# A change to a kernel

A Trainium2 kernel in raw Bass. Each change is traced through the code before it is run; then its result is given, and at the end why.

## The inputs

From the reference program:

~~~python
kernel_name = 'mk_prb_d2_jaxref_r8_4517a7'
~~~

The reference program's inputs, by name, type and shape:

~~~text
L0_attn_h: float32 [16, 256, 128]
L0_attn_Wqvk: float32 [128, 384]
L0_attn_Wo: float32 [128, 128]
L0_ffn_router_w: float32 [8, 128]
L0_ffn_router_b: float32 [8]
L0_ffn_W: float32 [8, 128, 256]
L0_ffn_V: float32 [8, 128, 256]
L0_ffn_W_out: float32 [8, 256, 128]
L1_attn_Wq: float32 [8, 16, 16]
L1_attn_Wk: float32 [8, 16, 16]
L1_attn_Wv: float32 [8, 16, 16]
L1_attn_W1: float32 [128, 128]
L1_attn_W2: float32 [128, 128]
L1_attn_gn_w: float32 [128]
L1_attn_gn_b: float32 [128]
L1_ffn_Wr: float32 [128, 8]
L1_ffn_br: float32 [8]
L1_ffn_W1: float32 [8, 128, 512]
L1_ffn_b1: float32 [8, 512]
L1_ffn_W2: float32 [8, 512, 128]
L1_ffn_b2: float32 [8, 128]
~~~

## The kernel

This version passes the check below. Parts that the changes do not touch are left out, as marked.

~~~python
from contextlib import ExitStack
import concourse.bass as bass
from concourse import mybir
F32 = mybir.dt.float32
F32R = mybir.dt.float32r
BF16 = mybir.dt.bfloat16
U32 = mybir.dt.uint32
ALU = mybir.AluOpType
ACT = mybir.ActivationFunctionType
AX = mybir.AxisListType
ds = bass.ds
P = 128
B, S, D = 16, 256, 128
N = B * S
NT = N // P
TB = S // P
EPS = 1e-5
H0, HD0 = 16, 8
# ... lines 19 to 26 left out
CLEARS = 8
# ... lines 28 to 31 left out
GH = 4
G0 = B * H0 // GH
G1 = B * H1 // GH
MIDDLE = 39
GPB0 = H0 // GH
RING = 8
# ... lines 38 to 41 left out
FIND = 21
# ... lines 43 to 50 left out
SLOT_ROWS = 64
# ... lines 52 to 61 left out
def build(nc, a, out):
    ctx = ExitStack()
    with ctx:
        def sb(name, shape, dt=F32, where=ctx):
            return where.enter_context(nc.sbuf_tensor(name, shape, dt))
# ... lines 67 to 72 left out
        ident = sb("ident", [P, P])
# ... lines 74 to 79 left out
        before = sb("before", [P, P], BF16)
# ... lines 81 to 98 left out
        era = ExitStack()
        w1_raw = sb("w1_raw", [P, 2 * P + PROJ1], where=era)
        y_top = sb("y_top", [P, NT, D], where=era)
        v_all = sb("v_all", [P, NT, H0 + 1, HD0], where=era)
# ... lines 103 to 133 left out
        act_s = sb("act_s", [P, 2, FH0], where=era)
        act_t = sb("act_t", [P, 2, FH0], where=era)
        act_g = sb("act_g", [P, 2, 2, FH0], where=era)
# ... lines 137 to 143 stand in the diff
        k_st = sb("k_st", [P, PAIRS, GH, S], BF16, where=era)
        qk_p = sb("qk_p", [P, 4, PARTS0, S], BF16, where=era)
        qk_rest = sb("qk_rest", [P, 2, 2, S], where=era)
# ... lines 147 to 150 left out
        with ExitStack() as part:
            stats1 = sb("stats1", [P, NT, 6], where=part)
            o_ring = sb("o_ring", [P, 2, S], where=part)
# ... lines 154 to 158 left out
        era = ExitStack()
# ... lines 160 to 197 left out
        ps = ctx.enter_context(nc.psum_tensor("ps", [P, 8, 512], F32))
        x_in = [sem(f"x_in{c}") for c in range(len(ARRIVE) - 1)]
        w_in, late_in, experts_in = sem("w_in"), sem("late_in"), sem("experts_in")
        zeroed = sem("zeroed")
# ... lines 202 to 218 left out
        early_done, early_max, late_done, late_max = (sem(n) for n in ("early_done", "early_max", "late_done", "late_max"))
        early_left, st_right = sem("early_left"), sem("st_right")
        mtr_done, mneg_done = sem("mtr_done"), sem("mneg_done")
        mrow_in = [sem(f"mrow_in{r}") for r in range(4)]
        early_cut, late_cut = sem("early_cut"), sem("late_cut")
        st_done, exp_done, pv_done, o_evac = sem("st_done"), sem("exp_done"), sem("pv_done"), sem("o_evac")
        o_turned, wv_put, wv_mm = sem("o_turned"), sem("wv_put"), sem("wv_mm")
        inverted = sem("inverted")
        v_here = sem("v_here")
        rden_done = sem("rden_done")
        wvn_done, wo_mm, at_put, x_attn, x1_done = (sem(n) for n in ("wvn_done", "wo_mm", "at_put", "x_attn", "x1_done"))
# ... lines 230 to 257 left out
        def num(g): return g[0] * RING + g[1]
        def div(g, by): return g[0] * (RING // by) + g[1] // by
        def plus(g, k): return g[0], g[1] + k
        def at(g, size): return g[1] % size
        def known(g): return isinstance(g[0], int)
        def run_groups(slot, middle=None, tail=0):
            for n in range(G0 + tail):
# ... lines 265 to 268 left out
            for s in range(B + 1 + TAIL1):
                step(s)
        def pair_added(b):
            return BRING + 2 + 6 * b // 5
        def pair_counted(b):
            return BRING + 4 + 6 * b // 5 if b <= 12 else 4 * b + 10 - (b == B - 1)
        def heads_turned(b, t):
            return 4 * b + 8 + (t if b < B - 2 else 0)
        def attention_added(b):
            return 4 * b + 10 if b < B - 1 else LAST
        def half_ring(g, after):
            return (g[1] - after) // 2 % 2
        def past(g, n):
            return not known(g) or num(g) >= n
        def due(g, after):
            if (g[1] - after) % 2 or not past(g, after) or known(g) and num(g) - after >= 2 * B:
                return None
            return div(plus(g, -after), 2)
        def within(g, total):
            return not known(g) or num(g) < total
# ... lines 289 to 321 left out
        LAST = G0 + TAIL0 - 1
# ... lines 323 to 327 left out
        def ps_qk(u): return ps[:, 4 * u + 1, :]
        def ps_v(u): return ps[:, 4 * u + 3, 0:TB * (D + E)].rearrange("p (t c) -> p t c", t=TB)
        def ps_s(c): return ps[:, c, :]
        def ps_st(c): return ps[:, 3 + c, :]
        def ahead_of_all(g): return known(g) and num(g) == 1
        ps_o = ps[:, 6, 0:S]
        ps_m = ps[0:2 * GH, 6, S:S + P]
        def ps_heads(t): return ps[:, 6, 2 * S - (t + 1) * P:2 * S - t * P]
        ps_tok = ps[:, 7, 0:S]
        ps_at0 = ps[:, 7, S:2 * S]
        ps_slots = ps[0:SLOT_ROWS, 7, S:S + 2 * SLOT_TILES]
        def ps_count(n): return ps[:, 7, n * S:(n + 1) * S]
        by_expert = [P, NT, E]
# ... lines 341 to 344 left out
        def _(sp):
# ... lines 346 to 373 left out
            sp.wait_ge(zeroed, 2)
            for u in range(2):
                sp.dma_start(k_st[u * HALF + R0:u * HALF + R0 + 1, :, :, :].rearrange("o r n t -> o (r n t)").rearrange("o (n t) -> o n t", t=P),
                             ones_h[0:PAIRS * GH * S // P, :]).then_inc(ones_row, 16)
            expert_weights = ((w_up, "w_up"), (w_dn, "w_dn"))
            def load_expert(which, e):
                w, name = expert_weights[which]
                sp.dma_start(w[:, ds(e, 1), :, :], a[name][:, ds(e, 1), :, :]).then_inc(experts_in, 16)
# ... lines 382 to 389 left out
            def move_max(g):
                r = at(g, RING)
                sp.wait_ge(mneg_done, num(g) + 1)
# ... lines 393 to 398 left out
            def clear(c):
                rows = y_tok.rearrange("(p r) d -> p (r d)", p=P).rearrange("p (c n k) -> p c n k", c=CLEARS, k=512)
                sp.dma_start(rows[:, c], zero[:, :].unsqueeze(1).broadcast_to([P, 2 * N * D // P // CLEARS // 512, 512])).then_inc(cleared, 16)
            def bring_experts(k, brought):
                sp.wait_ge(y_out, SLOTS // P * 16)
                for c, y in enumerate((y_top, y_more)):
                    sp.dma_start(y[:, ds(k * (NT // 8), NT // 8), :],
                                 y_tok[ds(k * (N // 8) + c * N, N // 8)].rearrange("(t p) d -> p t d", p=P)).then_inc(brought, 16)
            def slot(g):
# ... lines 408 to 417 left out
                if num(g) == 2 * E + 1:
                    sp.wait_ge(zeroed, 6)
# ... lines 420 to 426 left out
                if g[1] % 2 == 1 and within(plus(g, 7), G0):
                    far = plus(g, 7)
                    sp.wait_ge(st_done, num(g) + 1)
                    if at(far, GPB0) == 0:
                        wait_stored(div(far, GPB0))
# ... lines 432 to 436 left out
            def load_raw(name, e, u):
                sp.dma_start(w_raw[:, u, :], a[name][:, ds(e, 1), :].rearrange("p o f -> p (o f)")).then_inc(raw_in[u], 16)
            def load_first(e):
                sp.dma_start(w1_first[:, :], a["w1_first"][:, ds(e, 1), :].rearrange("p o f -> p (o f)")).then_inc(first_in, 16)
# ... lines 441 to 458 left out
            def load_gate(j, e):
                sp.dma_start(gate_b[:, e, :], gate_rows[e:e + 1, ds(j * BLK, BLK)].broadcast_to([P, BLK])).then_inc(gate_in[e], 16)
            def store(j):
                sp.wait_ge(x2_done, j + 1)
                sp.dma_start(out[ds(j * BLK, BLK)].rearrange("(t p) d -> p t d", p=P), x[:, ds(j * TPB, TPB), :]).then_inc(out_done, 16)
# ... lines 464 to 483 left out
        def _(pool):
# ... lines 485 to 488 left out
            nc.gpsimd.memset(eps[:, :], EPS).then_inc(zeroed, 1)
            nc.gpsimd.memset(ones_h[:, :], 1.0).then_inc(zeroed, 1)
# ... lines 491 to 498 stand in the diff
            def middle_parts(b, v):
                pool.wait_ge(qk_res, b + 1 + CREDIT)
# ... lines 501 to 504 left out
            def add_router_bias():
                pool.wait_ge(late_in, LATE_IN * 16)
                pool.wait_ge(v_put, B + CREDIT)
                nc.gpsimd.tensor_tensor(logits0[:, :, :], v_all[:, :, H0, :], rb0[:, :].unsqueeze(1).broadcast_to(by_expert), ALU.add).then_inc(route_p, 1)
            add_router_bias()
# ... lines 510 to 517 stand in the diff
            def weigh_best(c):
                pool.wait_ge(route_d, c + 1)
                nc.gpsimd.tensor_tensor(r_a[:, 1, :, :], r_a[:, 0, :, :], rank_e[:, :].unsqueeze(1).broadcast_to(by_expert), ALU.mult)\
# ... lines 521 to 529 left out
            def place_choices():
                pool.wait_ge(route_p, 5)
                both = [P, 2, NT, E]
                nc.gpsimd.tensor_tensor(r_a[:, :, :, :], picked[:, :, :, :], rank[:, :, :].unsqueeze(1).broadcast_to(both), ALU.mult).then_inc(route_p, 1)
# ... lines 534 to 539 left out
            def add_experts(b):
                pool.wait_ge(gathered[b // 2 % 2], b // 4 * 32 + 32)
                if b <= 12:
                    pool.wait_ge(x_attn, b + 1)
# ... lines 544 to 559 left out
            def slot(g):
# ... lines 561 to 574 left out
                if g[1] % GPB0 == 2 and past(g, GPB0 + 2) and within(plus(g, GPB0 - 2), G0):
                    pool.wait_ge(pv_done, num(g) - 2)
# ... lines 577 to 607 left out
            def step(b):
# ... lines 609 to 612 left out
                if b >= 1:
                    pool.wait_ge(z_a, b)
                    tiles = z[:, (b - 1) % 2, :, :]
                    nc.gpsimd.tensor_tensor(tiles, tiles, gn_w[:, :].unsqueeze(1).broadcast_to([P, TB, D]), ALU.mult).then_inc(z_b, 1)
# ... lines 617 to 629 left out
            for b in range(B + 1):
# ... lines 631 to 633 left out
                for k in ((0,), (1,), (2, 3), (4,), (5, 6), (7,))[b - 8] if 8 <= b < 14 else ():
                    pool.wait_ge(gates_done, k + 1)
                    tiles = slice(k * (NT // PARTS), (k + 1) * (NT // PARTS))
                    nc.gpsimd.tensor_tensor(order[:, tiles, :, :], order[:, tiles, :, :],
                                            p1[:, tiles, :].unsqueeze(2).broadcast_to([P, NT // PARTS, E, E]), ALU.mult).then_inc(gates_done, 1)
# ... lines 639 to 658 left out
        def _(act):
# ... lines 660 to 671 left out
            def parts0(b, v):
# ... lines 673 to 677 left out
                nc.scalar.activation(qk_p[:, v, 1:7:5, :], ps_qk(u).rearrange("p (c t) -> p c t", c=2), ACT.Copy).then_inc(qk_hi, 1)
                act.wait_ge(v_mm, b + 1 + CREDIT)
                nc.scalar.activation(v_all[:, ds(b * TB, TB), :, :].rearrange("p t h d -> p t (h d)"),
                                     ps_v(u), ACT.Copy).then_inc(v_put, 1)
                if more(b, 3):
                    normalise0(b + 3, (v + 3) % 4)
            act.wait_ge(zeroed, 1)
# ... lines 685 to 692 left out
            nc.scalar.activation(warm[:, :], eps[:, :], ACT.Exp)
            def negate_max(g):
                act.wait_ge(mtr_done, num(g) + 1)
# ... lines 696 to 706 stand in the diff
                nc.scalar.activation(of_tile[:, some, 0, :], in_tile[:, some, :], ACT.Copy, scale=places[:, P + 2 * NT:P + 2 * NT + 1]).then_inc(tiles_known, 1)
            def put_heads0(b, t):
                act.wait_ge(wv_mm, 2 * b + t + 1 if b < B - 2 else 2 * b + 2)
                if b >= 2:
                    act.wait_ge(wo_mm, b - 1)
                nc.scalar.activation(wvn[:, b % 2, t * P:(t + 1) * P], ps_heads(t if b >= B - 2 else 0), ACT.Copy).then_inc(wvn_done, 1)
            for n in range(2):
                negate_max((0, n))
# ... lines 715 to 722 stand in the diff
                            put_heads0(b, t)
                if within(g, G0):
                    act.wait_ge(st_done, num(g) + 1)
                    if past(g, 3):
                        act.wait_ge(pv_done, num(g) - 2)
                    nc.scalar.activation(probs[:, at(g, HELD), :, :], ps[:, 3:6, :], ACT.Exp, scale=float(D) ** -0.5)\
                      .then_inc(exp_done, 1)
                if 0 <= num(g) - MARK < 4:
                    mark_tokens(num(g) - MARK)
                if num(g) == G0:
                    deviation1(1, EARLY)
                if num(g) == G0 + 1:
                    act.wait_ge(rstd_ready, B + 2)
                    normalise(0, 0)
                if num(g) == G0 + 2:
                    normalise(1, 1)
                if num(g) == G0 + 3:
                    high_x(0, 0)
                if num(g) == LAST:
# ... lines 742 to 746 left out
            def middle():
                for c in range(SLOTS // 512):
                    act.wait_ge(xgt_mm, c + 1)
                    nc.scalar.activation(xgT[:, c * 512:(c + 1) * 512], ps[:, c, :], ACT.Copy).then_inc(xgt_put, 1)
# ... lines 751 to 769 left out
            def normalise(b, u):
                if not isinstance(b, int) or b >= 7:
                    act.wait_ge(rstd_ready, B + 4)
                for t in range(TB):
                    n = b * TB + t
                    nc.scalar.activation(xn1_ring[:, u, t, :], x[:, ds(n, 1), :].rearrange("p o c -> p (o c)"), ACT.Identity,
                                         bias=shift[:, ds(n, 1)], scale=rstd[:, ds(n, 1)]).then_inc(xn_second, 1)
            def high_x(b, v):
                act.wait_ge(tr_done, B + b + 1)
                nc.scalar.activation(r32(x_hl[:, 0, ds(b * S, S)]), ps_t1(v % 2), ACT.Copy).then_inc(xh_put, 1)
            run_groups(slot, middle, TAIL0)
            def parts(b, v):
                u = v % 2
                act.wait_ge(p1_mm, b + 1 + CREDIT)
                nc.scalar.activation(sg[:, ds(b * TB, TB), :], p1_both(u)[:, :, D + E:PROJ1], ACT.Silu).then_inc(sg_put, 1)
# ... lines 785 to 803 left out
            def halve(b):
# ... lines 805 to 807 left out
                nc.scalar.activation(q_odd[:, b % 2, :], qk1[:, b, 0, :], ACT.Copy, scale=odd_rows[:, 0:1]).then_inc(halved, 1)
            def evacuate1(b):
# ... lines 810 to 812 left out
                nc.scalar.activation(o1[:, :], ps_o1, ACT.Copy).then_inc(o1_evac, 1)
# ... lines 814 to 873 left out
        def _(dve):
# ... lines 875 to 973 left out
            def mark_tiles(n):
                some = slice(n * NT // 2, (n + 1) * NT // 2)
                shape = [P, NT // 2, SLOT_TILES]
                nc.vector.tensor_tensor(in_tile[:, some, :], tile_of.rearrange("p c t -> p (c t)")[:, some].unsqueeze(2).broadcast_to(shape),
                                        places[:, CAP // SLOT_ROWS:CAP // SLOT_ROWS + SLOT_TILES].unsqueeze(1).broadcast_to(shape), ALU.is_equal).then_inc(tiles_marked, 1)
            def mark_rows(n):
                some = slice(n * 2 * NT // MARKS, (n + 1) * 2 * NT // MARKS)
                shape = [P, 2 * NT // MARKS, SLOT_ROWS]
                nc.vector.tensor_tensor(of_row[:, some, :], row.rearrange("p c t -> p (c t)")[:, some].unsqueeze(2).broadcast_to(shape),
                                        places[:, 0:SLOT_ROWS].unsqueeze(1).broadcast_to(shape), ALU.is_equal).then_inc(rows_marked, 1)
            def take_slots():
                dve.wait_ge(slots_mm, 1)
                for half in range(2):
                    rows = slice(half * SLOT_ROWS, (half + 1) * SLOT_ROWS)
                    nc.vector.tensor_copy(found[rows, :, :], ps_slots.rearrange("p (u c k) -> p u c k", u=2, k=2)[:, :, :, half]).then_inc(slots_put, 1)
# ... lines 989 to 999 left out
            def take_weights():
                dve.wait_ge(expert_rows, ST * 16)
                nc.vector.tensor_tensor(p_both[:, 0, :], xg[:, :, D], which[:, 0, :], ALU.mult).then_inc(weighted, 1)
                nc.vector.tensor_tensor(p_both[:, 1, :], xg[:, :, D + 1], which[:, 1, :], ALU.mult).then_inc(weighted, 1)
                dve.wait_ge(weighted, 2)
                nc.vector.tensor_tensor(p_slot[:, :], p_both[:, 0, :], p_both[:, 1, :], ALU.add).then_inc(weighted, 1)
            def weigh_experts():
# ... lines 1007 to 1009 left out
                nc.vector.tensor_tensor(pick_p[:, 1, :], r_s[:, 1, 0, :], pick_p[:, 0, :], ALU.mult).then_inc(weights_here, 1)
# ... lines 1011 to 1022 left out
            def row_max_early(g):
                dve.wait_ge(early_done, num(g) + 1)
                first = 3 if ahead_of_all(g) else 0
                nc.vector.tensor_reduce(m8[:, at(g, 2), :, 0], ps[:, first, :].rearrange("p (h k) -> p h k", h=GH), AX.X, ALU.max).then_inc(early_max, 1)
# ... lines 1027 to 1041 left out
            def stats_of(b):
                dve.wait_ge(x1_half, (b + 1) * 2)
                dve.wait_ge(x_attn, b + 1)
                for t in range(b * TB, (b + 1) * TB):
                    nc.vector.bn_stats(stats1[:, t, :], x[:, t, :]).then_inc(x1_done, 1)
            def slot(g):
                n = num(g)
                ahead_of_it = within(plus(g, 2), G0) and n != MIDDLE
                if ahead_of_it:
                    row_max_late(plus(g, 2))
                if n == COUNT:
# ... lines 1053 to 1060 stand in the diff
                    if attention_added(b) == n:
                        add_attention(b)
                if n == FIND + 1:
# ... lines 1064 to 1092 left out
            def shift_of(n, tiles):
                dve.wait_ge(std_ready, B // 2 + n)
                nc.vector.reciprocal(rstd[:, tiles], std[:, tiles]).then_inc(rstd_ready, 1)
                dve.wait_ge(rstd_ready, B + 2 * n - 1)
                nc.vector.scalar_tensor_tensor(out=shift[:, tiles], in0=moments[:, tiles, 0], scalar=-1.0, in1=rstd[:, tiles],
                                               op0=ALU.mult, op1=ALU.mult).then_inc(rstd_ready, 1)
# ... lines 1099 to 1117 stand in the diff
                nc.vector.tensor_tensor(tiles, tiles, ps_at0.rearrange("p (t c) -> p t c", t=TB), ALU.add).then_inc(x_attn, 1)
            def middle():
                row_max((0, MIDDLE + 2))
                take_weights()
                for e in range(E):
# ... lines 1123 to 1125 left out
                    nc.vector.tensor_tensor(act_t[:, :, :].rearrange("p c t -> p (c t)"), ps[:, 2 + e % 2, :],
                                            act_s[:, :, :].rearrange("p c t -> p (c t)"), ALU.mult).then_inc(gate_s, 1)
# ... lines 1128 to 1130 left out
                    nc.vector.tensor_tensor(act_g[:, e % 2, :, :].rearrange("p c t -> p (c t)"), ps[:, e % 2, :],
                                            act_t[:, :, :].rearrange("p c t -> p (c t)"), ALU.mult).then_inc(gated, 1)
# ... lines 1133 to 1140 left out
            def parts(b, v):
                u = v % 2
                dve.wait_ge(qk1_mm, b + 1)
                nc.vector.tensor_tensor(qk1[:, ds(b, 1), :, :].rearrange("p o c t -> p (o c) t"), ps_qk1(u).rearrange("p (c t) -> p c t", c=2),
                                        gam[:, :, :], ALU.mult).then_inc(qk1_put, 1)
                dve.wait_ge(sg_put, b + 1)
                nc.vector.tensor_copy(v1[:, ds(b * TB, TB), :], p1_both(u)[:, :, 0:D + E]).then_inc(lg1_put, 1)
# ... lines 1148 to 1154 left out
            def normalise_heads(b):
# ... lines 1156 to 1160 left out
                nc.vector.reciprocal(rs1[:, b % 2, :, :], sd1[:, b % 2, :, :]).then_inc(rden_done, 1)
                dve.wait_ge(rden_done, b + 1)
                nc.vector.tensor_tensor(z[:, b % 2, :, :].rearrange("p t (h d) -> p t h d", h=H1),
                                        ret[:, b % 2, :, :].rearrange("p t (h d) -> p t h d", h=H1),
                                        rs1[:, b % 2, :, :].unsqueeze(3).broadcast_to([P, TB, H1, HD1]), ALU.mult).then_inc(z_a, 1)
            def add_retention(b):
                dve.wait_ge(wo_mm, B + b + 1)
                tiles = x[:, b * TB:(b + 1) * TB, :]
                nc.vector.tensor_tensor(tiles, tiles, ps_at1.rearrange("p (t c) -> p t c", t=TB), ALU.add).then_inc(x_attn, 1)
# ... lines 1170 to 1174 left out
            def heads_step(s):
                if s < B:
                    dve.wait_ge(s1_done, s + 1)
                    for i in (2 * s, 2 * s + 1):
                        if i >= 3:
                            dve.wait_ge(pv1_done, i - 2)
                        nc.vector.tensor_tensor(sc[:, i % 3, :, 0:2 * P].rearrange("p h (j t) -> p h j t", t=P), diagonal(i % 2),
                                                upto[:, :].unsqueeze(1).unsqueeze(1).broadcast_to([P, GH, 2, P]), ALU.mult).then_inc(masked, 1)
# ... lines 1183 to 1240 left out
            def keep_experts():
# ... lines 1242 to 1244 left out
                nc.vector.tensor_tensor(gates[:, :, :], up_to, p1[:, :, :], ALU.mult).then_inc(gates_done, 1)
            run_steps(heads_step)
            def gate_expert(j, e):
# ... lines 1248 to 1256 left out
                nc.vector.scalar_tensor_tensor(out=acc[:, :] if e == 0 else yt[:, e % 2, :], in0=ps[:, 4 + e % 2, :], scalar=b2[:, e:e + 1],
                                               in1=gate_b[:, e, :], op0=ALU.add, op1=ALU.mult).then_inc(yv, 1)
# ... lines 1259 to 1262 left out
            dve.wait_ge(x_attn, 2 * B)
# ... lines 1264 to 1282 left out
        def _(pe):
# ... lines 1284 to 1309 left out
            def keep_on(bank, n):
                for _ in range(n):
                    nc.tensor.matmul(ps[:, bank, :].rearrange("p (h k) -> p h k", h=GH), ident_h[:, :],
                                     mask_qk[:, :].unsqueeze(1).broadcast_to([P, GH, P]), start=True, stop=True, skip_group_check=True)
            def stacks(g, u, n, rows):
                r = at(g, RING)
                return (st[u * HALF:u * HALF + rows, r // 2, r % 2 * 2 + n, :] for st in (q_st, k_st))
            def before_it(g): return 1 if num(g) == 2 else num(g)
            def scores_at(g): return ps_st if ahead_of_all(g) else ps_s
            def mask_early(g):
                if past(g, 2):
                    pe.wait_ge(early_max, before_it(g))
                nc.tensor.matmul(scores_at(g)(0).rearrange("p (h k) -> p h k", h=GH), ident_h[:, :],
                                 mask_qk[:, :].unsqueeze(1).broadcast_to([P, GH, P]), start=True, stop=False, skip_group_check=True)
            def mask_late(g):
                if past(g, 2):
                    pe.wait_ge(late_max, before_it(g))
                for c in (1, 2):
                    nc.tensor.matmul(scores_at(g)(c).rearrange("p (h k) -> p h k", h=2)[:, :, P:S], ident_h[:, :],
                                     mask_qk[:, :].unsqueeze(1).broadcast_to([P, 2, P]), start=True, stop=False, skip_group_check=True)
            def early(g, u, n):
                qs, ks = stacks(g, u, n, R0)
                h = 2 * u + n
                return nc.tensor.matmul(scores_at(g)(0)[:, h * P:(h + 1) * P], qs[:, 0:P], ks[:, 0:P], start=False, stop=True, skip_group_check=True)
# ... lines 1334 to 1336 left out
            def turned_first(g, u, n):
                qs, ks = stacks(g, u, n, R0 + 1)
                return nc.tensor.matmul(ps_st(1 + u)[:, n * S:(n + 1) * S], ks[:, 0:P], qs[:, :], start=True, stop=True, skip_group_check=True)
# ... lines 1340 to 1343 left out
            def scores_alone(g):
                if at(g, RING) % 2 == 0:
                    pe.wait_ge(stack_in[at(g, RING) // 2], div(g, RING) * 64 + 64)
# ... lines 1347 to 1359 left out
            def scores(g):
                far = plus(g, 3)
                both = within(far, G0)
                if both:
                    if at(far, RING) % 2 == 0:
                        pe.wait_ge(stack_in[at(far, RING) // 2], div(far, RING) * 64 + 64)
                    for n in range(2):
                        for u in range(2):
                            last = late(far, u, n)
                    last.then_inc(late_done, 1)
                if past(g, 1):
                    pe.wait_ge(exp_done, num(g))
                else:
                    pe.wait_ge(late_max, 2)
                    pe.wait_ge(early_max, 2)
                pe.wait_ge(mrow_in[at(g, 4)], div(g, 4) * 16 + 16)
                for n in range(2):
                    if both:
                        left = early(far, 0, n)
                    right = turned_second(g, 1, n)
                if both:
                    left.then_inc(early_left, 1)
                right.then_inc(st_right, 1)
                for n in range(2):
                    for u in range(2):
                        turned_first(g, u, n)
                if both:
                    pe.wait_ge(early_left, num(far) + 1)
                pe.wait_ge(st_right, num(g) + 1)
                for n in range(2):
                    if both:
                        right = early(far, 1, n)
                    left = turned_second(g, 0, n)
                if both:
                    right.then_inc(early_done, 1)
                left.then_inc(st_done, 1)
            def turn_max(g):
                pe.wait_ge(late_max, num(g) + 1)
                pe.wait_ge(early_max, num(g) + 1)
                if past(g, 1):
                    pe.wait_ge(mneg_done, num(g))
                nc.tensor.transpose(ps_m, m8[:, at(g, 2), :, :].rearrange("p h t -> p (h t)"), ident[:, :]).then_inc(mtr_done, 1)
            def weigh(g):
                k, u, n = at(g, GPB0), at(g, RING) // GPB0, num(g) + 2
# ... lines 1404 to 1423 stand in the diff
                for n, lhs in enumerate((before, ones_h)):
                    last = nc.tensor.matmul(ps_count(n), lhs[:, :], chosen[:, :, :].rearrange("p t e -> p (t e)"), start=True, stop=True)
                last.then_inc(counted, 1)
            for n in range(3):
                if n == 1:
                    pe.wait_ge(qk_res, B + CREDIT)
                    pe.wait_ge(v_put, B + CREDIT)
                scores_alone((0, n))
                if n:
                    keep_on(7, 2)
                    turn_max((0, n - 1))
                    keep_on(7, 2)
            def slot(g):
                n, k = num(g), g[1] % GPB0
                if n == COUNT:
                    count()
                if n < 2:
                    keep_on(7, 3)
                if within(plus(g, 3), G0):
                    mask_late(plus(g, 3))
                if n < 2:
                    keep_on(7, 2)
                if n == FIND + 1:
                    pe.wait_ge(slots_put, 2)
                for b in range(B):
                    if attention_added(b) == n:
                        attention_out(b)
                    for t in range(TB):
                        if heads_turned(b, t) == n:
                            turn_heads(b, t)
# ... lines 1454 to 1463 stand in the diff
                    mask_early(plus(g, 3))
                if within(g, G0):
                    scores(g)
                if past(g, 2) and within(plus(g, -2), G0):
                    weigh(plus(g, -2))
                if n == G0 + 1:
                    pe.wait_ge(early_max, G0)
                    transposes(0, 0)
                if n == G0 + 3:
                    pe.wait_ge(late_max, G0)
                    transposes(1, 1)
                if n == LAST:
                    pe.wait_ge(consts_ready, 6)
                    pe.wait_ge(exp_done, G0)
            def transposes(b, u):
                pe.wait_ge(xn_second, (b + 1) * TB)
                pe.wait_ge(xl_put, b + 1)
                for t in range(TB):
                    last = nc.tensor.transpose(ps_t1(u)[:, t * P:(t + 1) * P], xn1_ring[:, u, t, :], ident[:, :])
# ... lines 1483 to 1487 left out
            def products(b, v):
# ... lines 1489 to 1496 left out
                if b == 1:
                    pe.wait_ge(x_attn, B)
# ... lines 1499 to 1501 left out
            def find_slots():
                pe.wait_ge(rows_marked, MARKS)
                pe.wait_ge(tiles_known, 8)
                for n in range(2 * NT):
# ... lines 1506 to 1525 stand in the diff
                pe.wait_ge(wv_put, min(2 * b + 3, G0 // 2))
                for t in range(TB):
                    last = nc.tensor.matmul(ps_at0[:, t * P:(t + 1) * P], wvn[:, b % 2, t * P:(t + 1) * P], w_o[:, :], start=True, stop=True)
                last.then_inc(wo_mm, 1)
            def middle():
# ... lines 1531 to 1534 left out
                pe.wait_ge(early_max, n + 3)
# ... lines 1536 to 1571 left out
            def scores1(s):
# ... lines 1573 to 1577 left out
                def product(k, h):
                    odd, key, query = ((0, 1, 1), (0, 0, 0), (1, 1, 1), (1, 0, 0), (0, 0, 1), (1, 0, 1))[k]
                    rows = slice(32 * h, 32 * h + (2 * HD1 if odd else HD1))
# ... lines 1581 to 1592 left out
            def weigh1(s, k):
                pe.wait_ge(masked, 2 * s + 1 + k)
                pe.wait_ge(copied, 2 * s + 1 + k)
                if k == 0:
# ... lines 1597 to 1599 left out
                    if s >= 4:
                        pe.wait_ge(x_attn, B + s - 3)
# ... lines 1602 to 1648 left out
            def step(s):
# ... lines 1650 to 1660 left out
                if s == B + 2:
                    pe.wait_ge(gates_done, PARTS + 2)
                    pe.wait_ge(x_attn, 2 * B - 2)
# ... lines 1664 to 1720 left out
def prepare(inputs, np):
    i = {k: np.ascontiguousarray(v) for k, v in inputs.items()}
    at = np.arange(P)
    tables = np.zeros((P, 2, P), np.float32)
    tables[:, 0, :] = np.where(at[None, :] > at[:, None], np.float32(NEG), np.float32(0))
    tables[:, 1, :] = (at[:, None] < at[None, :])
    ex = np.arange(E)
    gamma = (1.0 - np.exp(np.linspace(np.log(1.0 / 512.0), np.log(1.0 / 32.0), H1))).astype(np.float32).astype(np.float64)
    place = np.arange(S)
    gam = np.stack([np.repeat(gamma[:, None] ** k, HD1, axis=0) for k in (place[None, :], -place[None, :])], axis=1)
# ... lines 1731 to 1737 stand in the diff
            m[h, :, h, :] = w[h]
        return m.reshape(P, P)
    qvk = i["L0_attn_Wqvk"]
    return {
        "h": np.ascontiguousarray(i["L0_attn_h"].reshape(NT, P, D).transpose(1, 0, 2)),
        "ident": np.eye(P, dtype=np.float32),
        "tables": tables,
        "upto": (at[:, None] <= at[None, :]).astype(np.float32),
# ... lines 1746 to 1767 left out
~~~

## The check

Each version is built for the chip and then run in the instruction-level simulator with its race detector on. The run must end, and the outputs must be finite and agree with the reference within bounds. A version can fail by a data race, a semaphore race, a deadlock, NaN or inf, wrong values, a read of memory that it has not written, or a refusal by the build. The simulator fills memory that was never written with NaN and refuses most reads of bytes that still belong to an earlier tile.

## Change 1, to the kernel above

~~~diff
--- before.py
+++ after.py
@@ -137,7 +137,7 @@
         wv_tok = sb("wv_tok", [P, 2, TB, D], where=era)
         wvn = sb("wvn", [P, 2, S], where=era)
         rden = sb("rden", [P, 2, TB, 2 * GH], where=era)
-        v_ring = sb("v_ring", [P, 2, TB, H0, 2 * HD0], where=era)
+        v_ring = sb("v_ring", [P, 2, TB, H0 // 2, 6 * HD0], where=era)
         m8 = sb("m8", [P, 2, GH, TB], where=era)
         m_neg = sb("m_neg", [2 * GH, 4, P], BF16, where=era)
         q_st = sb("q_st", [P, PAIRS, GH, S], BF16, where=era)
@@ -491,8 +491,10 @@
             nc.gpsimd.memset(carry[:, :, 1:NT], 1.0).then_inc(zeroed, 1)
             nc.gpsimd.memset(carry[:, :, 0:1], 0.0).then_inc(zeroed, 1)
             nc.gpsimd.memset(zero[:, :], 0.0).then_inc(zeroed, 1)
-            nc.gpsimd.memset(v_ring[:, :, :, :, :], 1.0).then_inc(zeroed, 1)
+            nc.gpsimd.memset(v_ring[:, :, :, :, :], 0.0).then_inc(zeroed, 1)
             pool.wait_ge(zeroed, 6)
+            nc.gpsimd.memset(v_ring.rearrange("p u t i c -> p (u t i) c")[:, :, HD0:5 * HD0 + 1:4 * HD0], 1.0).then_inc(zeroed, 1)
+            pool.wait_ge(zeroed, 7)
             def low0(b, v):
                 pool.wait_ge(qk_mid, b + 1)
                 nc.gpsimd.tensor_tensor(qk_p[:, v, 3:5, :], qk_rest[:, v % 2, :, :], qk_p[:, v, 2:6:3, :], ALU.subtract).then_inc(qk_lo, 1)
@@ -510,8 +512,8 @@
             low0(B - 1, 3)
             def put_values(b, u):
                 for t in range(TB):
-                    last = nc.gpsimd.tensor_copy(v_ring[:, u, t, :, 0:HD0],
-                                                 v_all[:, ds(b * TB + t, 1), 0:H0, :].rearrange("p o h d -> p (o h) d"))
+                    last = nc.gpsimd.tensor_copy(v_ring[:, u, t, :, :].rearrange("p i (k d) -> p i k d", d=HD0)[:, :, 0:5:4, :],
+                                                 v_all[:, ds(b * TB + t, 1), 0:H0, :].rearrange("p o (i k) d -> p (o i) k d", k=2))
                 last.then_inc(v_here, 1)
             for u in range(2):
                 put_values(u, u)
@@ -696,11 +698,11 @@
                 if past(g, 4):
                     act.wait_ge(mrow_in[at(g, 4)], div(g, 4) * 16)
                 nc.scalar.activation(m_neg[:, at(g, 4), :], ps_m, ACT.Copy, scale=-1.0).then_inc(mneg_done, 1)
-            def evacuate(g):
-                act.wait_ge(pv_done, num(g) + 1)
-                if past(g, 2):
-                    act.wait_ge(o_turned, num(g) - 1)
-                nc.scalar.activation(o_ring[:, at(g, 2), :], ps_o, ACT.Copy).then_inc(o_evac, 1)
+            def evacuate_pair(i):
+                act.wait_ge(pv_done, 2 * i + 2)
+                if i >= 2:
+                    act.wait_ge(o_turned, i - 1)
+                nc.scalar.activation(o_ring[:, i % 2, :], ps_o, ACT.Copy).then_inc(o_evac, 1)
             def mark_tokens(n):
                 act.wait_ge(tiles_marked, n + 1)
                 some = slice(n * NT // 2, (n + 1) * NT // 2)
@@ -715,8 +717,8 @@
             def slot(g):
                 if within(plus(g, 2), G0):
                     negate_max(plus(g, 2))
-                if past(g, 3) and within(plus(g, -3), G0):
-                    evacuate(plus(g, -3))
+                if num(g) % 2 == 0 and 4 <= num(g) <= G0 + 2:
+                    evacuate_pair(num(g) // 2 - 2)
                 for b in range(B):
                     for t in range(TB):
                         if heads_turned(b, t) == num(g):
@@ -1053,8 +1055,8 @@
                     take_counts()
                 if ahead_of_it:
                     row_max_early(plus(g, 2))
-                if n >= 5 and n % 2 == 1 and within(plus(g, -5), G0):
-                    divide_pair(plus(g, -5))
+                if n % 2 == 1 and 5 <= n <= G0 + 3:
+                    divide_pair((n - 5) // 2)
                 if n == FIND:
                     take_slots()
                 for b in range(B):
@@ -1099,19 +1101,18 @@
             def low_x(b, v):
                 dve.wait_ge(xh_put, b + 1)
                 nc.vector.tensor_tensor(r32(x_hl[:, 1, ds(b * S, S)]), ps_t1(v % 2), x_hl[:, 0, ds(b * S, S)], ALU.subtract).then_inc(xl_put, 1)
-            def divide_pair(g):
-                k, u, n = at(g, GPB0), at(g, RING) // GPB0, num(g) // 2
-                dve.wait_ge(o_turned, num(g) + 2)
-                if k == 0 and past(g, 8):
-                    dve.wait_ge(wv_mm, 2 * div(g, GPB0) - 2)
+            def divide_pair(i):
+                b, half = divmod(i, 2)
+                dve.wait_ge(o_turned, i + 1)
+                if half == 0 and b >= 2:
+                    dve.wait_ge(wv_mm, 2 * b - 2)
                 heads = ps_tok.rearrange("p (t h r) -> p t h r", t=TB, h=2 * GH)
-                nc.vector.reciprocal(rden[:, n % 2, :, :], heads[:, :, :, HD0]).then_inc(inverted, 1)
-                dve.wait_ge(inverted, n + 1)
-                nc.vector.tensor_tensor(wv_tok[:, u, :, k * GH * HD0:(k + 2) * GH * HD0].rearrange("p t (h d) -> p t h d", h=2 * GH),
-                                        heads[:, :, :, 0:HD0], rden[:, n % 2, :, :].unsqueeze(3).broadcast_to([P, TB, 2 * GH, HD0]), ALU.mult).then_inc(wv_put, 1)
+                nc.vector.reciprocal(rden[:, i % 2, :, :], heads[:, :, :, HD0]).then_inc(inverted, 1)
+                dve.wait_ge(inverted, i + 1)
+                nc.vector.tensor_tensor(wv_tok[:, b % 2, :, half * D // 2:(half + 1) * D // 2].rearrange("p t (h d) -> p t h d", h=2 * GH),
+                                        heads[:, :, :, 0:HD0], rden[:, i % 2, :, :].unsqueeze(3).broadcast_to([P, TB, 2 * GH, HD0]), ALU.mult).then_inc(wv_put, 1)
             def add_attention(b):
                 dve.wait_ge(wo_mm, b + 1)
-                dve.wait_ge(o_turned, min(4 * b + 7, G0))
                 if b > 12:
                     dve.wait_ge(x1_half, (b + 1) * 2)
                 tiles = x[:, ds(b * TB, TB), :]
@@ -1404,20 +1405,21 @@
                 pe.wait_ge(early_cut, num(g) + 1)
                 if k == 0:
                     pe.wait_ge(v_here, div(g, GPB0) + 1)
-                if past(g, 1):
-                    pe.wait_ge(o_evac, num(g))
+                if num(g) % 2 == 0 and num(g) >= 2:
+                    pe.wait_ge(o_evac, num(g) // 2)
                 pe.wait_ge(mneg_done, min(n + 3, G0))
                 if n >= 8 and n % GPB0 < TB:
                     pe.wait_ge(wvn_done, (n - 8) // GPB0 * TB + (n % GPB0 + 1 if n < G0 else TB))
+                rows = slice(k % 2 * 2 * HD0, k % 2 * 2 * HD0 + 4 * HD0)
                 for h in range(GH):
-                    nc.tensor.matmul(ps_o[32 * h:32 * h + 2 * HD0, :], v_ring[:, u, 0, k * GH + h, :],
+                    nc.tensor.matmul(ps_o[32 * h:32 * h + 4 * HD0, :], v_ring[:, u, 0, k // 2 * GH + h, rows],
                                      probs[:, at(g, HELD), 1 + h // 2, h % 2 * S:(h % 2 + 1) * S],
-                                     start=True, stop=False, skip_group_check=True)
+                                     start=(k % 2 == 0), stop=False, skip_group_check=True)
                 pe.wait_ge(late_cut, num(g) + 1)
                 for h in range(GH):
-                    last = nc.tensor.matmul(ps_o[32 * h:32 * h + 2 * HD0, P:S], v_ring[:, u, 1, k * GH + h, :],
+                    last = nc.tensor.matmul(ps_o[32 * h:32 * h + 4 * HD0, P:S], v_ring[:, u, 1, k // 2 * GH + h, rows],
                                             probs[:, at(g, HELD), 0, h * P:(h + 1) * P],
-                                            start=False, stop=True, skip_group_check=True)
+                                            start=False, stop=(k % 2 == 1), skip_group_check=True)
                 last.then_inc(pv_done, 1)
             def count():
                 pe.wait_ge(counted, 1)
@@ -1454,10 +1456,10 @@
                 if n == COUNT:
                     pe.wait_ge(counted, 3)
                 if n == FIND:
-                    pe.wait_ge(wv_put, (FIND - 4) // 2)
+                    pe.wait_ge(wv_put, (FIND - 5) // 2)
                     find_slots()
-                if past(g, 4) and within(plus(g, -4), G0):
-                    turn_out(plus(g, -4))
+                if n % 2 == 1 and 5 <= n <= G0 + 3:
+                    turn_out((n - 5) // 2)
                 if within(plus(g, 2), G0):
                     turn_max(plus(g, 2))
                 if within(plus(g, 3), G0):
@@ -1506,20 +1508,19 @@
                     last = nc.tensor.matmul(ps_slots, of_row[:, n, :], of_tile[:, n, :, :].rearrange("p u c -> p (u c)"),
                                             start=(n == 0), stop=(n == 2 * NT - 1), skip_group_check=True)
                 last.then_inc(slots_mm, 1)
-            def turn_out(g):
-                pe.wait_ge(o_evac, num(g) + 1)
-                if g[1] % 2 == 0 and past(g, 2):
-                    pe.wait_ge(wv_put, num(g) // 2)
-                if g[1] % GPB0 == 3 and past(g, 7):
-                    pe.wait_ge(x_attn, div(plus(g, -7), GPB0) + 1)
+            def turn_out(i):
+                pe.wait_ge(o_evac, i + 1)
+                if i >= 1:
+                    pe.wait_ge(wv_put, i)
+                if i % 2 == 1 and i >= 3:
+                    pe.wait_ge(x_attn, (i - 3) // 2 + 1)
                 for t in range(TB):
-                    last = nc.tensor.matmul(ps_tok.rearrange("p (t k c) -> p t k c", t=TB, k=2)[:, t, g[1] % 2, :], o_ring[:, at(g, 2), t * P:(t + 1) * P],
-                                            ident[:, :].rearrange("p (h k r) -> p h k r", k=2, r=2 * HD0)[:, :, 0, :], start=True, stop=True)
+                    last = nc.tensor.transpose(ps_tok[:, t * P:(t + 1) * P], o_ring[:, i % 2, t * P:(t + 1) * P], ident[:, :])
                 last.then_inc(o_turned, 1)
             def turn_heads(b, t):
                 pe.wait_ge(wv_put, (b + 1) * GPB0 // 2)
                 if heads_turned(b, t) >= G0 - 2:
-                    pe.wait_ge(o_evac, min(heads_turned(b, t) - 2, G0))
+                    pe.wait_ge(o_evac, min(heads_turned(b, t) // 2 - 1, G0 // 2))
                 nc.tensor.transpose(ps_heads(t if b >= B - 2 else 0), wv_tok[:, b % 2, t, :], ident[:, :]).then_inc(wv_mm, 1)
             def attention_out(b):
                 pe.wait_ge(wvn_done, TB * (b + 1))
@@ -1731,7 +1732,7 @@
     def rows(v):
         return np.ascontiguousarray(np.broadcast_to(v, (P,) + v.shape))
     def by_depth(w):
-        return np.ascontiguousarray(w.reshape(P, 2, 2, 2, 2, HD0).transpose(0, 5, 1, 3, 2, 4).reshape(P, P))
+        return np.ascontiguousarray(w.reshape(P, 2, 2, 2, 2, HD0).transpose(0, 5, 1, 2, 4, 3).reshape(P, P))
     def diagonal(w):
         m = np.zeros((H1, HD1, H1, HD1), np.float32)
         for h in range(H1):
~~~

### Trace

1. Hunks in order.
 - `v_ring`: [P,2,2,16,16] becomes [P,2,2,8,48], 4096 to 6144 bytes per partition.
 - Pool set-up: `v_ring` is zeroed, ones go to columns 8 and 40, `zeroed` reaches 7.
 - `put_values`: head pairs go to columns 0-7 and 32-39.
 - ACT: `evacuate` becomes `evacuate_pair`, bank 6 to `o_ring`, `o_evac`, at even slots 4 to 66.
 - DVE: `divide_pair(i)` at odd slots 5 to 67; `add_attention` loses its `o_turned` wait.
 - PE `weigh`: M=32, start only on even groups, stop only on odd ones, `o_evac` wait on even groups.
 - PE slot: `turn_out(i)` at odd slots, as a full transpose into bank 7; the FIND wait and the `turn_heads` count are restated.
 - `by_depth`: permutation changed.

2. Pool set-up. Does `pool.wait_ge(zeroed, 6)` cover the zero fill? The printed increments are eps, ones_h, two carry, zero and v_ring: six. The ones memset follows the wait, then `zeroed, 7`. SP's waits for 2 and 6 are still met. `HD0:5*HD0+1:4*HD0` is 8:41:32, columns 8 and 40. Every byte of `v_ring` is written before `put_values`. The operands are SBUF on Pool, which is legal. Closed.

3. Values and rows. `(k d)` with d=8 gives k=6, and `0:5:4` picks columns 0-7 and 32-39; the source pairs heads 2i and 2i+1. The shapes are [P,8,2,8] on both sides. For k even, `rows` is 0:32: value, one at 8, zeros. For k odd it is 16:48: sixteen zeros, values at 16-23, one at 24. Each product thus adds zero to the other head's sixteen rows. Group k member h holds head 8(k//2)+2h+k%2.

4. Does q/k agree? Head = 8a+4b+2c+e. The stack index `u`, `r % 2 * 2 + n` suggests position 8a+4u+2(r%2)+n. In the old order this gave head 4k+h, matching the old value index. The new order is 8a+4b+2e+c, so b=u, e=r%2, c=n, and the head is 8a+4u+2n+k%2 = 8a+2h+k%2, matching step 3. The stack loads are left out, but the old version fits this reading. After the transpose, column 16(2h+k%2) carries natural order into `wv_tok`, 64 columns per half. Closed.

5. Bank 6 conflicts with ACT. At even slot n ACT runs `negate_max(n+2)` and then `evacuate_pair(n//2-2)`, which needs `pv_done` n-2 from PE slot n-1. `negate_max` needs that slot's `turn_max`, which follows `turn_heads`, so the evacuation starts after both. `weigh(n-2)` waits `o_evac` (n-2)/2, exactly that evacuation. At n=4 this is pair 0, count 1; at n=40 it is pair 18, count 19. At n=64 no `turn_max` runs, but `turn_heads(14,·)` waits min(31,32)=31, pair 30. At 68 it waits 32, pair 31, evacuated at slot 66. No cycle. Closed.

6. Bank 7. `turn_out(i)` at slot 2i+5 waits `o_evac` i+1 and `wv_put` i, so the earlier read of `ps_tok` is over. For b < 15, `attention_out(b)` at 4b+10 follows `turn_out(2b+2)` at 4b+9 and waits `wv_put` 2b+3. Does the removed `o_turned` wait expose `add_attention`? The next `turn_out` is i=2b+3 at 4b+11, waiting `x_attn` b+1. For i=31 that is 15, b=14, added at slot 66. FIND: transposes through i=7 were issued by slot 19, and `wv_put` (21-5)//2=8 covers them. `turn_out(7)` waited `x_attn` 3, so the slot-18 addition is done too. `take_slots` is guarded by `slots_put` at slot 22. COUNT is left out; the old version's half-filled pairs could not survive a count at odd slots from 5 on, and at even slots the pairs already turned are the same as before. Closed.

7. Rings. `o_ring` reuse: `evacuate_pair(i)` waits `o_turned` i-1, the transpose of pair i-2. `wv_tok` reuse: half 0 of b waits `wv_mm` 2b-2, the turns of b-2. `rden` is used in order on DVE, with the `inverted` wait before its read. `v_ring` refill waits `pv_done` g-2, and its previous occupant's last group is g-3. Closed.

8. Accumulation in bank 6. Group 0 is weighed in slot 2 with `start=(k % 2 == 0)`; group 1 in slot 3 with start False throughout. What does PE write to bank 6 in between? In slot 3, before `weigh`, comes `turn_max(plus(g, 2))`: `nc.tensor.transpose(ps_m, ...)`, where `ps_m = ps[0:2 * GH, 6, S:S + P]`. It is an fp32 transpose into quadrant 0 of the very bank whose columns 0:S hold the open sum. The Trainium skill (PSUM page) says a first_mm write clears the written bits of the whole 2 KiB bank in every quadrant it touches, data untouched, and a later matmul without it overwrites where the bit is clear.

9. Does the transpose carry first_mm? The call prints no flag, and the skill does not state its default. If it lacked the flag, an fp32 transpose, which sets bits like a matmul, would be expected to add to older contents: `turn_max((0, 1))` would add to `turn_max((0, 0))` in `ps_m`, with no printed start matmul in bank 6 between them. The old version computes correct maxima, so the transpose most plausibly starts its own group. The old `weigh` opened and closed each group with no transpose between its matmuls, so it was safe.

10. Consequence. In slot 3 quadrant 0's bits are clear over `ps_o`. The first odd matmul for h=0 overwrites rows 0-31: rows 0-15 take the product with sixteen zero columns, 0. The second adds 0 on P:S. Head 0's values and its denominator in row 8 vanish. Should only the eight written partitions be cleared, `turn_heads(b, 1)` at odd slot 4b+9 still transposes into all 128 partitions of bank 6 between `weigh(4b+6)` and `weigh(4b+7)`: at slot 9 it clears every quadrant, so all four even heads lose their denominators for pair 3.

11. What follows: `nc.vector.reciprocal(rden..., heads[:, :, :, HD0])` takes 1/0, infinite, then `ALU.mult` multiplies it by value 0, giving NaN in `wv_tok`, and through `w_o` in x. `skip_group_check=True` on the `weigh` matmuls suggests the check does not refuse the open group.

12. Remaining: `weigh` operands are [128,32] stationary at quadrant-aligned outputs, and the transposes are fp32 into one bank. Both are legal. The growth of 2 KiB cannot be totalled.

13. Ranking: waits, layout and permutation close. The accumulation kept open across `turn_max` and `turn_heads` does not, and it is lost in fixed PE order on every schedule from the first pair. The zero denominators make the expected first symptom non-finite numbers rather than finite wrong ones. The remaining doubt is the transpose's flag, which is inferred.

Verdict before the run: it produces NaN or inf (chance of passing: 14 in 100).

### Result

The version produced NaN or inf.

~~~text
NonfiniteError: rden has 2048 nonfinite elements, 12.5%
~~~

## Trying a fix

Steps 8 to 10 found it: between the even and odd `weigh`, `turn_max` clears quadrant 0. The message fits: one `rden` reciprocal writes 128 × 16 = 2048 elements, and 12.5% is two per partition, head 0 at both `t`. Issuing both groups' products back to back closes the gap.

~~~diff
--- before.py
+++ after.py
@@ -1403,5 +1403,7 @@
             def weigh(g):
                 k, u, n = at(g, GPB0), at(g, RING) // GPB0, num(g) + 2
-                pe.wait_ge(early_cut, num(g) + 1)
+                if k % 2 == 0:
+                    pe.wait_ge(early_cut, num(g) + 1)
+                    pe.wait_ge(late_cut, num(g) + 1)
                 if k == 0:
                     pe.wait_ge(v_here, div(g, GPB0) + 1)
@@ -1411,15 +1413,18 @@
                 if n >= 8 and n % GPB0 < TB:
                     pe.wait_ge(wvn_done, (n - 8) // GPB0 * TB + (n % GPB0 + 1 if n < G0 else TB))
-                rows = slice(k % 2 * 2 * HD0, k % 2 * 2 * HD0 + 4 * HD0)
-                for h in range(GH):
-                    nc.tensor.matmul(ps_o[32 * h:32 * h + 4 * HD0, :], v_ring[:, u, 0, k // 2 * GH + h, rows],
-                                     probs[:, at(g, HELD), 1 + h // 2, h % 2 * S:(h % 2 + 1) * S],
-                                     start=(k % 2 == 0), stop=False, skip_group_check=True)
-                pe.wait_ge(late_cut, num(g) + 1)
-                for h in range(GH):
-                    last = nc.tensor.matmul(ps_o[32 * h:32 * h + 4 * HD0, P:S], v_ring[:, u, 1, k // 2 * GH + h, rows],
-                                            probs[:, at(g, HELD), 0, h * P:(h + 1) * P],
-                                            start=False, stop=(k % 2 == 1), skip_group_check=True)
-                last.then_inc(pv_done, 1)
+                for j in range(2 if k % 2 else 0):
+                    it = plus(g, j - 1)
+                    rows = slice(j * 2 * HD0, j * 2 * HD0 + 4 * HD0)
+                    pe.wait_ge(early_cut, num(it) + 1)
+                    for h in range(GH):
+                        nc.tensor.matmul(ps_o[32 * h:32 * h + 4 * HD0, :], v_ring[:, u, 0, k // 2 * GH + h, rows],
+                                         probs[:, at(it, HELD), 1 + h // 2, h % 2 * S:(h % 2 + 1) * S],
+                                         start=(j == 0), stop=False, skip_group_check=True)
+                    pe.wait_ge(late_cut, num(it) + 1)
+                    for h in range(GH):
+                        last = nc.tensor.matmul(ps_o[32 * h:32 * h + 4 * HD0, P:S], v_ring[:, u, 1, k // 2 * GH + h, rows],
+                                                probs[:, at(it, HELD), 0, h * P:(h + 1) * P],
+                                                start=False, stop=(j == 1), skip_group_check=True)
+                    last.then_inc(pv_done, 1)
             def count():
                 pe.wait_ge(counted, 1)
~~~

Both groups now accumulate in the odd slot with no transpose into bank 6 between them. Even slots keep their waits, which also guard `turn_heads`. The even count of `pv_done` comes one slot later: for odd g, the exponential of g waits for products that follow `scores(g)`, while `negate_max` and `put_heads0` precede it on ACT, so no cycle appears. The risks are left-out users of `pv_done` or `probs`, and wrong values that the NaN hid. Chance of passing: 80 in 100.

The patched version failed with a data race.

~~~text
RaceCondition: Single-core race (core 0)
WRITE(xn1_ring) without proper synchronization with prior op READ(probs) which is PE instruction #2160, but this WRITE is only synchronized with PE instructions through #2154.
Prior Instruction I-8554 :  PE Matmult out=[dt.float32@ps_set+396288:[[4096, 32], [1, 256]]] in=[dt.float32@probs_set+4352:[[4608, 128], [1, 256]], dt.float32@v_ring_set+1104:[[1536, 128], [1, 32]]] start_tensor_calc=True stop_tensor_calc=False tile_size=(128, 32) tile_position=(0, 96) 
Current Instruction I-2299 : ACT Activation wait:S[rstd_ready]>=18 out=[dt.float32@xn1_ring_set:[[512, 128], [1, 128]]] in=[dt.float32@x_set:[[4096, 128], [1, 128]], dt.float32@shift_set:[[32, 128], [1, 1]], dt.float32@rstd_set:[[32, 128], [1, 1]], 0] func=ActivationFunctionType.Identity  update:S[xn_second]++1
~~~

### A second try, on top of the first

The first fault no longer shows; the run stops at another in the change. `xn1_ring` shares bytes with `probs`. The `v_ring` offset 1104 is 768 + 7 × 48, and the `probs` offset 4352 is 2 × 1536 + 1280: group 62, member 3. The writer waits for `rstd_ready` 18, which is B + 2, so it is `normalise(0, 0)` in slot 65. The original `evacuate` of group 62 ran in that slot and waited for `pv_done` 63 first. The change removed it there: `evacuate_pair(30)` in slot 64 waits only for 62, and slot 65 has neither evacuation nor exponential. The first try moved group 62's products from slot 64 to 65, but the count was already missing. ACT must wait for `pv_done` G0 - 1 before that write. `normalise(1, 1)` follows `evacuate_pair(31)`, which waits for 64.

~~~diff
--- before.py
+++ after.py
@@ -736,4 +736,5 @@
                 if num(g) == G0 + 1:
                     act.wait_ge(rstd_ready, B + 2)
+                    act.wait_ge(pv_done, G0 - 1)
                     normalise(0, 0)
                 if num(g) == G0 + 2:
~~~

The wait restores the count that ACT held at this point in the original. PE reaches it in slot 65 before `transposes(0, 0)`, and its printed waits up to there need only ACT work of slot 64 or earlier, so no cycle appears. The values get past the point of the old NaN. What remains is another left-out reuse of `probs`, `o_ring` or `v_ring` that leaned on the removed waits, or a late mismatch of values. Chance of passing: 74 in 100.

The patched version passed the check.

The run confirms both patches together in the simulator; the patched version was not run on a chip. They cure both faults and give up issuing the even group's products one slot earlier. The first try ties "2048 elements" to a whole output, but the message calls 2048 nonfinite, so that reading is a guess. "Already missing" holds for the printed `pv_done` wait; whether the race preceded the first try's move, no run shows.

## Why change 1 failed

The deciding rule is in the Trainium skill's PSUM page: a `first_mm` write clears the written bits of the whole 2 KiB bank in each quadrant it touches, and a later write without it overwrites where the bit is clear. Before the change every group opened and closed within one `weigh`, so no transpose fell inside a sum.

The second fault follows another rule: a write into reused bytes has to be ordered after their last read. A count that comes only from an evacuation can be missing at a later write when the evacuations become fewer. In the patched version group 62 is weighed in slot 65, after `turn_out(30)`, so an order gained through that transpose would no longer cover its reads.

By the measured rule a chip would lose the sum too (not run), if the transpose starts its own group; its flag is not printed.

The trace in hindsight. Steps 8 to 10 decided it and hold in the simulator. Step 9 was an inference about the transpose's flag; the first failure and the passing run support it. Of step 10's two readings, one head in eight matches the 12.5% better than all four even heads of pair 3, which would give half, though the count of 2048 elements stays unexplained. The patched version leaves `turn_max` and `turn_heads(b, 1)` where they were and moves the products instead. Step 7 looked at reuse within `o_ring`, `wv_tok`, `rden` and `v_ring`, but not at `xn1_ring` over `probs`, where the second message arose; the moved products make that a question for the patched order, and no run settles it for the change alone. Step 4's stack layout and step 6's count slot rest on left-out lines. The permutation and the value layout stand unaltered in the patched version, which supports them in the simulator.

To carry over. When a change keeps a PSUM sum open across two calls, list every TensorE write, transposes included, that falls between them in the same bank and quadrant, even at other columns. When it makes a wait rarer or moves a read later, list the writers into reused bytes that leaned on that wait.
